# A change to a kernel

A Trainium2 kernel in Tile. Each change is traced through the code before it is run; then its result is given, and at the end why.

## The inputs

From the reference program:

~~~python
kernel_name = 'mk_conv_attn_hybrid_d4_conv_nchw128_1f9ecd'
~~~

The reference program's inputs, by name, type and shape:

~~~text
x: float32 [4, 128, 64, 64]
L0_conv_proj_w: float32 [128, 128]
L0_conv_in_proj_w: float32 [512, 128]
L0_conv_conv_w: float32 [256, 1, 4]
L0_conv_conv_b: float32 [256]
L0_conv_x_proj_w: float32 [40, 256]
L0_conv_dt_proj_w: float32 [256, 8]
L0_conv_dt_proj_b: float32 [256]
L0_conv_A_log: float32 [256, 16]
L0_conv_D: float32 [256]
L0_conv_out_proj_w: float32 [128, 256]
L1_conv_W_fc: float32 [128, 128]
L1_conv_b_fc: float32 [128]
L1_conv_gamma: float32 [128]
L1_conv_beta: float32 [128]
L2_attn_W: float32 [384, 128]
L2_attn_b: float32 [384]
L2_ffn_gate_w: float32 [64, 128]
L2_ffn_gate_b: float32 [64]
L2_ffn_weight1: float32 [64, 129, 512]
L2_ffn_weight2: float32 [64, 513, 128]
L3_attn_Wq: float32 [128, 128]
L3_attn_bq: float32 [128]
L3_attn_Wk: float32 [128, 128]
L3_attn_bk: float32 [128]
L3_attn_Wv: float32 [128, 128]
L3_attn_bv: float32 [128]
L3_ffn_gate_w: float32 [64, 128]
L3_ffn_gate_b: float32 [64]
L3_ffn_weight1: float32 [64, 129, 512]
L3_ffn_weight2: float32 [64, 513, 128]
~~~

## The kernel

This version passes the check below. Parts that the changes do not touch are left out, as marked.

~~~python
from contextlib import ExitStack
import concourse.bass as bass
import concourse.tile as tile
from concourse import mybir
from concourse._compat import with_exitstack
F32 = mybir.dt.float32
BF16 = mybir.dt.bfloat16
FP8 = mybir.dt.float8e4
AF = mybir.ActivationFunctionType
ALU = mybir.AluOpType
AX = mybir.AxisListType
PSUM = bass.MemoryType.PSUM
DRAM = bass.MemoryType.DRAM
P = 128
B = 4
C = 128
N = 4096
CH = 512
NCH = N // CH
NB = N // P
E = 64
HF = 512
TOPK = 8
def bc(ap, n):
    return ap.unsqueeze(1).to_broadcast([ap.shape[0], n, ap.shape[1]])
def bc_last(ap, n):
    return ap.unsqueeze(len(ap.shape)).to_broadcast([*ap.shape, n])
class Net:
    def __init__(self, tc, a):
        self.tc, self.nc, self.a = tc, tc.nc, a
    def setup(self, ctx):
# ... lines 32 to 35 left out
        self.ident = cst[:, 0:P]
        self.group = cst[:, P : 2 * P]
        self.causal = cst[:, 2 * P : 3 * P]
        self.notfirst = cst[:, 3 * P : 3 * P + 1]
        self.notlast = cst[:, 3 * P + 1 : 3 * P + 2]
        self.ones = k.tile([P, P], F32, tag="ones", name="ones")
        nc.vector.memset(self.ones, 1.0)
        self.mean_w = k.tile([P, P], F32, tag="meanw", name="mean_w")
        nc.vector.memset(self.mean_w, 1.0 / C)
        self.eps = k.tile([P, 1], F32, tag="eps", name="eps")
# ... lines 46 to 51 left out
    def transposed(self, psum, out, src):
        p, f = src.shape
        ps = psum.tile([P, CH], F32, tag="ps", name="ps_tr")
        self.nc.tensor.transpose(ps[:f, :p], src, self.ident[:p, :p])
        self.nc.vector.tensor_copy(out, ps[:f, :p])
    def layer0(self):
        nc, tc, a = self.nc, self.tc, self.a
        DS, DR, T = 16, 8, 1024
        NT = N // T
        with ExitStack() as ctx:
            wp = ctx.enter_context(tc.tile_pool(name="l0w", bufs=1))
            w2 = ctx.enter_context(tc.tile_pool(name="l0p", bufs=2))
            w3 = ctx.enter_context(tc.tile_pool(name="l0s", bufs=2))
            bcp = ctx.enter_context(tc.tile_pool(name="l0bc", bufs=4))
            dp = ctx.enter_context(tc.tile_pool(name="l0d", bufs=3, space=DRAM))
            ps = ctx.enter_context(tc.tile_pool(name="l0ps", bufs=4, space=PSUM))
# ... lines 68 to 76 left out
            with tc.tile_pool(name="l0t", bufs=2) as tp:
# ... lines 78 to 95 left out
                for h in range(2):
                    for j in range(4):
# ... lines 98 to 101 left out
                        pp = ps.tile([P, CH], F32, tag="ps", name="ps_w")
# ... lines 103 to 106 left out
                    pp = ps.tile([P, CH], F32, tag="ps", name="ps_w")
# ... lines 108 to 112 left out
            def before_scan(b, c):
                t0 = c * T
                xt = w2.tile([P, T + 3], F32, tag="xt", name="xt", bufs=3)
# ... lines 116 to 124 left out
                        pc = ps.tile([P, CH], F32, tag="ps", name="ps_c")
# ... lines 126 to 133 left out
                        pz = ps.tile([P, CH], F32, tag="ps", name="ps_z")
# ... lines 135 to 141 left out
                    px = ps.tile([P, CH], F32, tag="ps", name="ps_x")
# ... lines 143 to 148 left out
                sp = w3.tile([P, 2, T], F32, tag="sp", name="sp", bufs=1)
                for s in range(T // CH):
                    sl = slice(s * CH, (s + 1) * CH)
                    for h in range(2):
                        pd = ps.tile([P, CH], F32, tag="ps", name="ps_d")
# ... lines 154 to 162 left out
            def scan(b, c, xt, xc, zs, dl, dx, bcd):
                y = [yps.tile([P, T], F32, tag=f"y{h}", name=f"y{h}") for h in range(2)]
                for n in range(DS):
                    bt = bcp.tile([P, 2, T], F32, tag="bt", name="bt")
                    rows = bass.AP(
# ... lines 168 to 196 left out
                for s in range(T // CH):
                    sl = slice(s * CH, (s + 1) * CH)
                    po = ps.tile([P, CH], F32, tag="ps", name="ps_o")
# ... lines 200 to 204 left out
            todo = [(b, c) for b in range(B) for c in range(NT)]
            ready = before_scan(*todo[0])
            for nxt in [*todo[1:], None]:
                now = ready
                if nxt:
                    ready = before_scan(*nxt)
# ... lines 211 to 217 left out
    def layer1(self):
        nc, tc, a = self.nc, self.tc, self.a
        HALF = 16.0 * 16.0 / 4.0
        with ExitStack() as ctx:
            wp = ctx.enter_context(tc.tile_pool(name="l1w", bufs=1))
            tp = ctx.enter_context(tc.tile_pool(name="l1t", bufs=2))
            ps = ctx.enter_context(tc.tile_pool(name="l1ps", bufs=4, space=PSUM))
            gps = ctx.enter_context(tc.tile_pool(name="l1g", bufs=2, space=PSUM))
            wT = wp.tile([P, P], F32, tag="wT", name="wT")
# ... lines 227 to 240 left out
            pg = ps.tile([P, CH], F32, tag="ps", name="ps_gm")
# ... lines 242 to 246 left out
            pg = ps.tile([P, CH], F32, tag="ps", name="ps_gv")
            nc.tensor.matmul(pg[:, :B], self.group, nmr, start=True, stop=True)
            nc.scalar.activation(rstd, pg[:, :B], AF.Sqrt, bias=self.eps)
            nc.vector.reciprocal(rstd, rstd)
            nc.vector.scalar_tensor_tensor(nmr, gm, -1.0, rstd, ALU.mult, ALU.mult)
            stats = wp.tile([P, B, NCH, 6], F32, tag="stats1", name="stats1")
            for b in range(B):
                norm = lambda out, x: nc.scalar.activation(
                    out, x, AF.Identity, scale=rstd[:, b : b + 1], bias=nmr[:, b : b + 1]
                )
                xn = wp.tile([P, N], F32, tag="xn", name="xn")
                nc.sync.dma_start(xn, self.x1[b])
                norm(xn, xn)
                hb = wp.tile([P, N], F32, tag="u", name="hb")
                hc = tp.tile([P, NB], F32, tag="hc", name="hc")
                pc = ps.tile([P, CH], F32, tag="ps", name="ps_hc")
                for c in range(NCH):
                    sl = slice(c * CH, (c + 1) * CH)
                    sq = tp.tile([P, CH], F32, tag="ta", name="sq")
                    nc.scalar.activation(sq, xn[:, sl], AF.Square)
                    ph = ps.tile([P, CH], F32, tag="ps", name="ps_h")
                    nc.tensor.matmul(ph, self.ones, sq, start=True, stop=True)
                    nc.vector.tensor_scalar(hb[:, sl], ph, 0.5, -HALF, ALU.mult, ALU.add)
                    for v in range(CH // P):
                        nc.tensor.matmul(
                            pc[:, c * 4 + v : c * 4 + v + 1], sq[:, v * P : (v + 1) * P], self.ones[:, 0:1],
                            start=True, stop=True,
                        )
                nc.vector.tensor_scalar(hc, pc[:, :NB], 0.5, -HALF, ALU.mult, ALU.add)
                inc = wp.tile([P, NB, N], FP8, tag="inc", name="inc")
                deg = tp.tile([P, NB, 4], F32, tag="deg", name="deg", bufs=1)
                xs = wp.tile([P, NB, 3, P], BF16, tag="xs", name="xs")
                for v in range(NB):
                    for q in range(4):
                        pq = gps.tile([P, 2 * CH], F32, tag="g", name="ps_g")
                        for s in range(2):
                            sl = slice((2 * q + s) * CH, (2 * q + s + 1) * CH)
                            nc.tensor.matmul(
                                pq[:, s * CH : (s + 1) * CH], xn[:, v * P : (v + 1) * P], xn[:, sl],
                                start=True, stop=True,
                            )
                        sl = slice(2 * q * CH, 2 * (q + 1) * CH)
                        nc.vector.scalar_tensor_tensor(
                            inc[:, v, sl], pq, hc[:, v : v + 1], hb[:, sl], ALU.subtract, ALU.is_gt,
                            accum_out=deg[:, v, q : q + 1], saturate=False,
                        )
                    if v % 4 == 3:
                        pe = ps.tile([P, CH], F32, tag="ps", name="ps_e")
                        for i in range(4):
                            u = v - 3 + i
                            nc.tensor.matmul(
                                pe[:, i * P : (i + 1) * P], xn[:, u * P : (u + 1) * P], wT, start=True, stop=True
# ... lines 299 to 301 left out
                        nc.vector.tensor_tensor(xe, pe.rearrange("p (i c) -> p i c", c=P), bc(bfc, 4), ALU.add)
                        self.split3([xs[:, v - 3 : v + 1, k, :] for k in range(3)], xe, tmp)
                rdeg = tp.tile([P, NB], F32, tag="rdeg", name="rdeg")
                nc.vector.tensor_reduce(rdeg, deg, AX.X, ALU.add)
                nc.vector.tensor_scalar(rdeg, rdeg, 1.0, None, ALU.max)
                nc.vector.reciprocal(rdeg, rdeg)
                es = wp.tile([P, NB, 3, P], BF16, tag="u", name="es")
                for g in range(NB // 4):
                    ed = tp.tile([P, 4, P], F32, tag="ta", name="ed")
                    tmp = tp.tile([P, 4, P], F32, tag="tb", name="etmp")
                    for i in range(4):
                        e = 4 * g + i
                        pe = ps.tile([P, CH], F32, tag="ps", name="ps_ed")
                        for v in range(NB):
                            nc.tensor.matmul(
                                pe[:, : 3 * P], inc[:, v, e * P : (e + 1) * P],
                                xs[:, v, :, :].rearrange("p k c -> p (k c)"),
                                start=v == 0, stop=v == NB - 1,
                            )
                        nc.vector.tensor_reduce(
                            ed[:, i, :], pe[:, : 3 * P].rearrange("p (k c) -> p c k", c=P), AX.X, ALU.add
                        )
                        nc.vector.tensor_scalar(ed[:, i, :], ed[:, i, :], rdeg[:, e : e + 1], None, ALU.mult)
                    self.split3([es[:, 4 * g : 4 * g + 4, k, :] for k in range(3)], ed, tmp)
                for c in range(NCH):
                    sl = slice(c * CH, (c + 1) * CH)
# ... lines 328 to 330 left out
                    pr = ps.tile([P, CH], F32, tag="ps", name="ps_r")
                    for i in range(4):
                        dg = tp.tile([P, P], F32, tag="dg", name="dg")
                        nc.vector.tensor_scalar(dg, self.ident, rdeg[:, 4 * c + i : 4 * c + i + 1], None, ALU.mult)
                        nc.tensor.matmul(pr[:, i * P : (i + 1) * P], self.ones, dg, start=True, stop=True)
                    rb = tp.tile([P, CH], F32, tag="tb", name="rb")
                    nc.scalar.copy(rb, pr)
                    pv = ps.tile([P, CH], F32, tag="ps", name="ps_v")
                    for e in range(NB):
                        for k in range(3):
                            nc.tensor.matmul(
                                pv, es[:, e, k, :], inc[:, e, sl],
                                start=e == 0 and k == 0, stop=e == NB - 1 and k == 2,
                            )
                    nc.vector.tensor_tensor(rb, pv, rb, ALU.mult)
                    nc.vector.tensor_tensor(rb, rb, xr, ALU.add)
                    nc.vector.bn_stats(stats[:, b, c, :], rb)
                    nc.scalar.dma_start(self.hg[b][:, sl], rb)
            bn = self.bn
            nc.vector.bn_aggr(bn[:, 2:4], stats.rearrange("p b c s -> p (b c s)"))
            nc.scalar.activation(bn[:, 0:1], bn[:, 3:4], AF.Sqrt, bias=self.eps)
            nc.vector.reciprocal(bn[:, 0:1], bn[:, 0:1])
# ... lines 353 to 560 stand in the diff
                nc.sync.dma_start(gb[r * E : (r + 1) * E, :], a[f"{name}_gate_b"])
# ... lines 562 to 589 stand in the diff
                nc.vector.match_replace(ch, m8, lg, -3.0e38)
                nc.vector.tensor_tensor(ch, lg, ch, ALU.not_equal)
                nmax = tp.tile([P, 1], F32, tag="nmax", name="nmax")
                nc.vector.tensor_scalar(nmax, m8[:, 0:1], -1.0, None, ALU.mult)
# ... lines 594 to 678 stand in the diff
]
_ROWS = ["L1_conv_b_fc", "L3_attn_bk", "L3_attn_bv"]
_INS = [
    "L0_conv_proj_w", "L0_conv_in_proj_w", "L0_conv_x_proj_w", "L0_conv_dt_proj_w", "L0_conv_A_log",
    "L0_conv_out_proj_w", "L1_conv_W_fc", "L2_attn_W", "L2_ffn_gate_w", "L2_ffn_weight1", "L2_ffn_weight2",
    "L3_attn_Wq", "L3_attn_Wk", "L3_attn_Wv", "L3_ffn_gate_w", "L3_ffn_weight1", "L3_ffn_weight2",
]
def kernel(**inputs):
    import numpy as np
    import concourse.bacc as bacc
    from concourse.bass_utils import run_bass_kernel_spmd
    i = {k: np.asarray(v) for k, v in inputs.items()}
    given = {n: i[n] for n in _INS}
    given["x"] = i["x"].reshape(B, C, N)
    given["L0_conv_conv_w"] = i["L0_conv_conv_w"].reshape(256, 4)
    given.update({n: i[n].reshape(-1, 1) for n in _COLS})
    given.update({n: i[n].reshape(1, -1) for n in _ROWS})
    given["L2_attn_b_col"] = i["L2_attn_b"].reshape(-1, 1)
    given["L2_attn_b_row"] = i["L2_attn_b"].reshape(1, -1)
# ... lines 698 to 706 left out
    arrays, aps = {}, {}
    for n, v in given.items():
        arrays[f"in_{n}"] = np.ascontiguousarray(v)
        aps[n] = nc.dram_tensor(f"in_{n}", v.shape, mybir.dt.from_np(v.dtype), kind="ExternalInput").ap()
    out = nc.dram_tensor("out_0", (B, C, N), F32, kind="ExternalOutput").ap()
    with tile.TileContext(nc) as tc:
        tile_kernel(tc, aps, out)
    got = run_bass_kernel_spmd(nc, [arrays], core_ids=[0])
    return got.results[0]["out_0"].reshape(B, C, 64, 64)
~~~

## The check

Each version is built for the chip and then run in the instruction-level simulator with its race detector on. The run must end, and the outputs must be finite and agree with the reference within bounds. A version can fail by a data race, a semaphore race, a deadlock, NaN or inf, wrong values, a read of memory that it has not written, or a refusal by the build. The simulator fills memory that was never written with NaN and refuses most reads of bytes that still belong to an earlier tile. Tile gives a tile its slot at its first write; tiles of one tag take their slots in the order in which the code first writes them, while other ready work may be reordered; a deadlock over slots is found when the kernel is built.

## Change 1, to the kernel above

~~~diff
--- before.py
+++ after.py
@@ -353,208 +353,262 @@
             nc.vector.tensor_tensor(bn[:, 0:1], bn[:, 0:1], vec[:, 0:1], ALU.mult)
             nc.vector.tensor_tensor(bn[:, 1:2], bn[:, 2:3], bn[:, 0:1], ALU.mult)
             nc.vector.tensor_tensor(bn[:, 1:2], vec[:, 1:2], bn[:, 1:2], ALU.subtract)
+    def layers23(self, out):
+        nc, tc = self.nc, self.tc
+        with ExitStack() as ctx:
+            pool = lambda name, bufs, **kw: ctx.enter_context(tc.tile_pool(name=name, bufs=bufs, **kw))
+            xp = pool("X", 1)
+            self.X = xp.tile([P, B, NB, P], F32, tag="X", name="X")
+            self.st = xp.tile([P, B, NB, 6], F32, tag="st", name="st")
+            self.nrm = xp.tile([P, B, 2, NB], F32, tag="nrm", name="nrm")
+            self.wp = pool("w23", 1)
+            self.sp = pool("s23", 2)
+            self.ps = pool("ps23", 7, space=PSUM)
+            self.sps = pool("ps23s", 1, space=PSUM)
+            self.layer1_end()
+            self.attn2()
+            self.ffn("L2_ffn")
+            self.attn3()
+            self.ffn("L3_ffn", out)
+    def bank(self, name):
+        return self.ps.tile([P, CH], F32, tag="ps", name=name)
+    def token_stats(self, b, c):
+        nc = self.nc
+        for i in range(4 * c, 4 * c + 4):
+            nc.vector.bn_stats(self.st[:, b, i, :], self.X[:, b, i, :])
+        if c < NCH - 1:
+            return
+        me, qe, mo, qo = (self.st[:, b, :, k] for k in (1, 2, 4, 5))
+        r, m = self.nrm[:, b, 0, :], self.nrm[:, b, 1, :]
+        d = self.sp.tile([P, NB], F32, tag="lnd", name="lnd")
+        nc.vector.tensor_tensor(d, me, mo, ALU.subtract)
+        nc.vector.tensor_tensor(d, d, d, ALU.mult)
+        nc.vector.tensor_tensor(r, qe, qo, ALU.add)
+        nc.vector.scalar_tensor_tensor(r, d, C / 4.0, r, ALU.mult, ALU.add)
+        nc.vector.tensor_tensor(m, me, mo, ALU.add)
+        nc.scalar.activation(r, r, AF.Sqrt, scale=1.0 / C, bias=self.eps)
+        nc.vector.reciprocal(r, r)
+        nc.vector.scalar_tensor_tensor(m, m, -0.5, r, ALU.mult, ALU.mult)
+    def normed(self, b, c, xn):
+        nc = self.nc
+        for i in range(4):
+            j = 4 * c + i
+            nc.gpsimd.tensor_scalar(
+                xn[:, i, :], self.X[:, b, j, :], self.nrm[:, b, 0, j : j + 1], self.nrm[:, b, 1, j : j + 1],
+                ALU.mult, ALU.add,
+            )
+        pt = self.bank("ps_xnT")
+        for i in range(4):
+            nc.tensor.transpose(pt[:, i * P : (i + 1) * P], xn[:, i, :], self.ident)
+        xnT = self.sp.tile([P, CH], F32, tag="xnT", name="xnT")
+        nc.scalar.copy(xnT, pt)
+        return xnT
+    def weightT(self, out, src):
+        p, f = src.shape
+        pt = self.bank("ps_w")
+        self.nc.tensor.transpose(pt[:f, :p], src, self.ident[:p, :p])
+        self.nc.vector.tensor_copy(out, pt[:f, :p])
     def layer1_end(self):
         nc = self.nc
         with self.tc.tile_pool(name="l1e", bufs=3) as tp:
             for b in range(B):
-                for c in range(4):
-                    sl = slice(c * 1024, (c + 1) * 1024)
-                    o = tp.tile([P, 1024], F32, tag="o", name="o")
+                for c in range(0, NCH, 2):
+                    sl = slice(c * CH, (c + 2) * CH)
+                    o = tp.tile([P, 2 * CH], F32, tag="o", name="o")
                     nc.scalar.dma_start(o, self.hg[b][:, sl])
-                    x = tp.tile([P, 1024], F32, tag="x", name="x")
+                    x = tp.tile([P, 2 * CH], F32, tag="x", name="x")
                     nc.sync.dma_start(x, self.x1[b][:, sl])
                     nc.scalar.activation(o, o, AF.Silu, scale=self.bn[:, 0:1], bias=self.bn[:, 1:2])
-                    nc.vector.tensor_tensor(self.X[:, b, sl], x, o, ALU.add)
-    def layernorms(self, ps, tp, b, out):
-        nc, X = self.nc, self.X
-        ready = None
-        for c in range(NCH + 1):
-            now = ready
-            if c < NCH:
-                x, o = X[:, b, c * CH : (c + 1) * CH], out(c)
-                pm = ps.tile([P, CH], F32, tag="ln", name="ps_m")
-                nc.tensor.matmul(pm, self.mean_w, x, start=True, stop=True)
-                nc.vector.tensor_tensor(o, x, pm, ALU.subtract)
-                sq = tp.tile([P, CH], F32, tag="lnsq", name="lnsq")
-                nc.scalar.activation(sq, o, AF.Square)
-                pv = ps.tile([P, CH], F32, tag="ln", name="ps_var")
-                nc.tensor.matmul(pv, self.mean_w, sq, start=True, stop=True)
-                sd = tp.tile([P, CH], F32, tag="lnsd", name="lnsd")
-                nc.scalar.activation(sd, pv, AF.Sqrt, bias=self.eps)
-                ready = o, sd
-            if now:
-                o, sd = now
-                nc.vector.reciprocal(sd, sd)
-                nc.vector.tensor_tensor(o, o, sd, ALU.mult)
-                yield c - 1
+                    for s in range(2):
+                        pt = self.bank("ps_x")
+                        for i in range(4):
+                            cs = slice(s * CH + i * P, s * CH + (i + 1) * P)
+                            os = slice(i * P, (i + 1) * P)
+                            nc.tensor.matmul(
+                                pt[:, os], x[:, cs], self.ident, is_transpose=True, start=i == 0, stop=False
+                            )
+                            nc.tensor.matmul(
+                                pt[:, os], o[:, cs], self.ident, is_transpose=True, start=False, stop=i == 3
+                            )
+                        nc.scalar.copy(
+                            self.X[:, b, 4 * (c + s) : 4 * (c + s) + 4, :].rearrange("p i c -> p (i c)"), pt
+                        )
+                        self.token_stats(b, c + s)
     def attn2(self):
-        nc, tc, a, X = self.nc, self.tc, self.a, self.X
+        nc, tc, a, X, ps = self.nc, self.tc, self.a, self.X, self.ps
         with ExitStack() as ctx:
             wp = ctx.enter_context(tc.tile_pool(name="a2w", bufs=1))
-            xp = ctx.enter_context(tc.tile_pool(name="a2x", bufs=2))
             tp = ctx.enter_context(tc.tile_pool(name="a2t", bufs=2))
             sp = ctx.enter_context(tc.tile_pool(name="a2s", bufs=6))
-            ps = ctx.enter_context(tc.tile_pool(name="a2ps", bufs=2, space=PSUM))
-            nps = ctx.enter_context(tc.tile_pool(name="a2n", bufs=1, space=PSUM))
             wT = wp.tile([P, 3, P], F32, tag="wT", name="wT2")
             w = wp.tile([P, 3, P], F32, tag="w", name="w2")
             nc.sync.dma_start(w, a["L2_attn_W"].rearrange("(k p) c -> p k c", p=P))
             for k in range(3):
-                self.transposed(ps, wT[:, k, :], w[:, k, :])
-            bqk = wp.tile([P, 2], F32, tag="bqk", name="bqk")
+                self.weightT(wT[:, k, :], w[:, k, :])
+            bias = wp.tile([P, 3, 2], F32, tag="bqk", name="bqk")
             for k in range(2):
-                nc.sync.dma_start(bqk[:, k : k + 1], a["L2_attn_b_col"][k * P : (k + 1) * P, :])
-            bkv = wp.tile([P, 2 * P], F32, tag="bkv", name="bkv")
-            nc.sync.dma_start(bkv, a["L2_attn_b_row"][:, P:].to_broadcast([P, 2 * P]))
-            for b in range(B):
-                xn = xp.tile([P, N], F32, tag="xn", name="xn2")
-                for _ in self.layernorms(ps, tp, b, lambda c: xn[:, c * CH : (c + 1) * CH]):
-                    pass
-                qT = wp.tile([P, N], F32, tag="qT", name="qT")
-                kT = wp.tile([P, N], F32, tag="kT", name="kT")
-                for c in range(NCH):
-                    sl = slice(c * CH, (c + 1) * CH)
-                    for k, out in enumerate((qT, kT)):
-                        pp = ps.tile([P, CH], F32, tag="ps", name="ps_qk")
-                        nc.tensor.matmul(pp, wT[:, k, :], xn[:, sl], start=True, stop=True)
-                        ex = tp.tile([P, CH], F32, tag="ex", name="ex")
-                        nc.vector.tensor_scalar(ex, pp, bqk[:, k : k + 1], 0.0, ALU.add, ALU.min)
-                        nc.scalar.activation(out[:, sl], pp, AF.Relu, bias=bqk[:, k : k + 1])
-                        nc.scalar.activation(ex, ex, AF.Exp)
-                        nc.vector.tensor_tensor(out[:, sl], out[:, sl], ex, ALU.add)
-                kv = wp.tile([P, NB, 2, P], F32, tag="kv", name="kv")
-                for j in range(0, NB, 2):
-                    pp = ps.tile([P, 2, 2, P], F32, tag="ps", name="ps_kv")
+                nc.sync.dma_start(bias[:, 0, k : k + 1], a["L2_attn_b_col"][k * P : (k + 1) * P, :])
+            nc.vector.tensor_scalar(bias[:, 1, :], bias[:, 0, :], -1.0, None, ALU.mult)
+            nc.vector.tensor_scalar(bias[:, 2, :], bias[:, 0, :], 1.0, None, ALU.add)
+            bv = wp.tile([P, P], F32, tag="bv", name="bv")
+            nc.sync.dma_start(bv, a["L2_attn_b_row"][:, 2 * P :].to_broadcast([P, P]))
+            v1s = [wp.tile([P, 4, P + 1], F32, tag=f"v1_{i}", name=f"v1_{i}") for i in range(3)]
+            for t in v1s:
+                nc.vector.memset(t[:, :, P : P + 1], 1.0)
+            def front(b, c):
+                xn = tp.tile([P, 4, P], F32, tag="xn", name="xn2")
+                xnT = self.normed(b, c, xn)
+                qk = []
+                for k in range(2):
+                    pp = self.bank("ps_qk")
+                    nc.tensor.matmul(pp, wT[:, k, :], xnT, start=True, stop=True)
+                    ex = tp.tile([P, CH], F32, tag="ex", name="ex")
+                    nc.scalar.activation(ex, pp, AF.Relu, scale=-1.0, bias=bias[:, 1, k : k + 1])
+                    nc.scalar.activation(ex, ex, AF.Exp, scale=-1.0)
+                    o = tp.tile([P, CH], F32, tag=f"qk{k}", name=f"qk{k}")
+                    nc.vector.scalar_tensor_tensor(o, pp, bias[:, 2, k : k + 1], ex, ALU.add, ALU.max)
+                    qk.append(o)
+                v1 = v1s[(b * NCH + c) % 3]
+                pv = self.bank("ps_v")
+                for i in range(4):
+                    nc.tensor.matmul(
+                        pv[:, i * P : (i + 1) * P], xnT[:, i * P : (i + 1) * P], wT[:, 2, :], start=True, stop=True
+                    )
+                nc.vector.tensor_tensor(v1[:, :, 0:P], pv.rearrange("p (i c) -> p i c", c=P), bc(bv, 4), ALU.add)
+                pk = self.bank("ps_kT")
+                for i in range(4):
+                    cs = slice(i * P, (i + 1) * P)
+                    nc.tensor.transpose(pk[:, cs], qk[1][:, cs], self.ident)
+                kt = tp.tile([P, CH], F32, tag="kt", name="kt")
+                nc.scalar.copy(kt, pk)
+                return *qk, v1, kt
+            state = {}
+            def back(b, c, qT, kT, v1, kt):
+                if c == 0:
+                    state["ps"] = self.sps.tile([P, P + 1], F32, tag="S", name="ps_S")
+                pa = self.bank("ps_a")
+                for i in range(4):
+                    cs = slice(i * P, (i + 1) * P)
+                    nc.tensor.matmul(pa[:, cs], kT[:, cs], qT[:, cs], start=True, stop=True)
+                AT = tp.tile([P, 4, P], F32, tag="AT", name="AT")
+                nc.vector.tensor_tensor(AT, pa.rearrange("p (i c) -> p i c", c=P), bc(self.causal, 4), ALU.mult)
+                for h in range(2):
+                    pn = self.bank("ps_n")[:, : 2 * (P + 1)].rearrange("p (i c) -> p i c", i=2)
                     for i in range(2):
-                        nc.tensor.matmul(
-                            pp[:, i, :, :].rearrange("p k c -> p (k c)"), xn[:, (j + i) * P : (j + i + 1) * P],
-                            wT[:, 1:3, :].rearrange("p k c -> p (k c)"), start=True, stop=True,
-                        )
-                    out = kv[:, j : j + 2, :, :].rearrange("p i k c -> p i (k c)")
-                    nc.vector.tensor_tensor(out, pp.rearrange("p i k c -> p i (k c)"), bc(bkv, 2), ALU.add)
-                    ex = tp.tile([P, 2, P], F32, tag="exk", name="exk")
-                    nc.vector.tensor_scalar(ex, kv[:, j : j + 2, 0, :], 0.0, None, ALU.min)
-                    nc.scalar.activation(ex, ex, AF.Exp)
-                    nc.vector.scalar_tensor_tensor(
-                        kv[:, j : j + 2, 0, :], kv[:, j : j + 2, 0, :], 0.0, ex, ALU.max, ALU.add
-                    )
-                S = None
-                for g in range(NB // 4):
-                    pa = ps.tile([P, 4, P], F32, tag="pa", name="ps_a")
-                    for i in range(4):
-                        cs = slice((4 * g + i) * P, (4 * g + i + 1) * P)
-                        nc.tensor.matmul(pa[:, i, :], kT[:, cs], qT[:, cs], start=True, stop=True)
-                    AT = tp.tile([P, 4, P], F32, tag="AT", name="AT")
-                    nc.vector.tensor_tensor(AT, pa, bc(self.causal, 4), ALU.mult)
-                    pn = nps.tile([P, CH], F32, tag="pn", name="ps_n")
-                    pd = nps.tile([P, CH], F32, tag="pd", name="ps_den")
-                    for i in range(4):
-                        j = 4 * g + i
-                        cs, os = slice(j * P, (j + 1) * P), slice(i * P, (i + 1) * P)
-                        for out, now, k in ((pn, kv[:, j, 1, :], 0), (pd, self.ones, 1)):
-                            nc.tensor.matmul(out[:, os], now, AT[:, i, :], start=True, stop=S is None)
-                            if S is not None:
-                                nc.tensor.matmul(out[:, os], S[:, k, :], qT[:, cs], start=False, stop=True)
-                        if j == NB - 1:
-                            continue
-                        pk = ps.tile([P, 2, P], F32, tag="ps", name="ps_s")
-                        nc.tensor.matmul(pk[:, 0, :], kv[:, j, 0, :], kv[:, j, 1, :], start=True, stop=True)
-                        nc.tensor.matmul(pk[:, 1, :], kv[:, j, 0, :], self.ones, start=True, stop=True)
-                        S, old = sp.tile([P, 2, P], F32, tag="S", name="S"), S
-                        if old is None:
-                            nc.vector.tensor_copy(S, pk)
-                        else:
-                            nc.vector.tensor_tensor(S, old, pk, ALU.add)
-                    rd = tp.tile([P, CH], F32, tag="rd", name="rd")
-                    nc.vector.tensor_scalar(rd, pd, 1e-6, None, ALU.add)
+                        j = 4 * c + 2 * h + i
+                        cs = slice((2 * h + i) * P, (2 * h + i + 1) * P)
+                        nc.tensor.matmul(pn[:, i, :], AT[:, 2 * h + i, :], v1[:, 2 * h + i, :], start=i == 0, stop=False)
+                        if j > 0:
+                            nc.tensor.matmul(pn[:, i, :], qT[:, cs], state["S"], start=False, stop=i == 1)
+                        if j < NB - 1:
+                            nc.tensor.matmul(state["ps"], kt[:, cs], v1[:, 2 * h + i, :], start=j == 0, stop=True, skip_group_check=True)
+                            S = sp.tile([P, P + 1], F32, tag="S", name="S")
+                            nc.scalar.copy(S, state["ps"])
+                            state["S"] = S
+                    rd = tp.tile([P, 2, 1], F32, tag="rd", name="rd")
+                    nc.vector.tensor_scalar(rd, pn[:, :, P : P + 1], 1e-6, None, ALU.add)
                     nc.vector.reciprocal(rd, rd)
-                    nc.vector.tensor_tensor(rd, pn, rd, ALU.mult)
-                    sl = slice(g * CH, (g + 1) * CH)
-                    nc.vector.tensor_tensor(X[:, b, sl], X[:, b, sl], rd, ALU.add)
+                    for i in range(2):
+                        x = X[:, b, 4 * c + 2 * h + i, :]
+                        nc.vector.scalar_tensor_tensor(x, pn[:, i, 0:P], rd[:, i, :], x, ALU.mult, ALU.add)
+                self.token_stats(b, c)
+            self.pipelined(front, back)
+    def pipelined(self, front, back):
+        todo = [(b, c) for b in range(B) for c in range(NCH)]
+        ready = front(*todo[0])
+        for k, (b, c) in enumerate(todo):
+            now = ready
+            if k + 1 < len(todo):
+                ready = front(*todo[k + 1])
+            back(b, c, *now)
     def attn3(self):
         nc, tc, a, X = self.nc, self.tc, self.a, self.X
-        BS = 256
-        NW = N // BS
+        NW = N // 256
         scale = float(C) ** -0.5
         with ExitStack() as ctx:
             wp = ctx.enter_context(tc.tile_pool(name="a3w", bufs=1))
-            xp = ctx.enter_context(tc.tile_pool(name="a3x", bufs=2))
             tp = ctx.enter_context(tc.tile_pool(name="a3t", bufs=2))
-            ps = ctx.enter_context(tc.tile_pool(name="a3ps", bufs=2, space=PSUM))
+            kp = ctx.enter_context(tc.tile_pool(name="a3k", bufs=4))
             wT = wp.tile([P, 3, P], F32, tag="wT", name="wT3")
             for k, n in enumerate("qkv"):
                 w = tp.tile([P, P], F32, tag="w", name="w3")
                 nc.sync.dma_start(w, a[f"L3_attn_W{n}"])
-                self.transposed(ps, wT[:, k, :], w)
+                self.weightT(wT[:, k, :], w)
             bq = wp.tile([P, 1], F32, tag="bq", name="bq")
             nc.sync.dma_start(bq, a["L3_attn_bq"])
             bkv = wp.tile([P, 2, P], F32, tag="bkv", name="bkv3")
             for k, n in enumerate("kv"):
                 nc.sync.dma_start(bkv[:, k, :], a[f"L3_attn_b{n}"].to_broadcast([P, P]))
-            for b in range(B):
-                xn = xp.tile([P, N], F32, tag="xn", name="xn3")
-                qT = xp.tile([P, N], F32, tag="qT", name="qT3")
-                for c in self.layernorms(ps, tp, b, lambda c: xn[:, c * CH : (c + 1) * CH]):
-                    sl = slice(c * CH, (c + 1) * CH)
-                    pp = ps.tile([P, CH], F32, tag="ps", name="ps_q")
-                    nc.tensor.matmul(pp, wT[:, 0, :], xn[:, sl], start=True, stop=True)
-                    nc.scalar.activation(qT[:, sl], pp, AF.Identity, bias=bq)
-                kv = wp.tile([P, NB, 2, P], F32, tag="kv", name="kv3")
-                ke = wp.tile([P, NB, P], F32, tag="ke", name="ke")
-                for j in range(0, NB, 2):
-                    pp = ps.tile([P, 2, 2, P], F32, tag="ps", name="ps_kv3")
+            chunks = {}
+            def front(b, c):
+                xn = tp.tile([P, 4, P], F32, tag="xn", name="xn3")
+                xnT = self.normed(b, c, xn)
+                pp = self.bank("ps_q")
+                nc.tensor.matmul(pp, wT[:, 0, :], xnT, start=True, stop=True)
+                qT = kp.tile([P, CH], F32, tag="qT", name="qT3")
+                nc.scalar.activation(qT, pp, AF.Identity, bias=bq)
+                kv = kp.tile([P, 4, 2, P], F32, tag="kv", name="kv3")
+                ke = kp.tile([P, 4, P], F32, tag="ke", name="ke")
+                for h in range(2):
+                    pp = self.bank("ps_kv")
                     for i in range(2):
+                        cs = slice((2 * h + i) * P, (2 * h + i + 1) * P)
                         nc.tensor.matmul(
-                            pp[:, i, :, :].rearrange("p k c -> p (k c)"), xn[:, (j + i) * P : (j + i + 1) * P],
+                            pp[:, i * 2 * P : (i + 1) * 2 * P], xnT[:, cs],
                             wT[:, 1:3, :].rearrange("p k c -> p (k c)"), start=True, stop=True,
                         )
                     nc.vector.tensor_tensor(
-                        kv[:, j : j + 2, :, :].rearrange("p i k c -> p i (k c)"),
-                        pp.rearrange("p i k c -> p i (k c)"),
-                        bc(bkv.rearrange("p k c -> p (k c)"), 2), ALU.add,
+                        kv[:, 2 * h : 2 * h + 2, :, :].rearrange("p i k c -> p i (k c)"),
+                        pp.rearrange("p (i c) -> p i c", i=2), bc(bkv.rearrange("p k c -> p (k c)"), 2), ALU.add,
                     )
-                    for i, m in enumerate((self.notfirst, self.notlast)):
-                        nc.vector.tensor_scalar(ke[:, j + i, :], kv[:, j + i, 0, :], m, None, ALU.mult)
-                for g in range(NW // 4):
-                    pm = ps.tile([P, 4, P], F32, tag="pm", name="ps_win")
-                    for i in range(4):
-                        n = 4 * g + i
-                        terms = [(kv[:, 2 * n, 0, :], 2 * n), (kv[:, 2 * n + 1, 0, :], 2 * n + 1)]
-                        if n > 0:
-                            terms += [(ke[:, 2 * n - 2, :], 2 * n - 2), (kv[:, 2 * n - 1, 0, :], 2 * n - 1)]
-                        if n < NW - 1:
-                            terms += [(kv[:, 2 * n + 2, 0, :], 2 * n + 2), (ke[:, 2 * n + 3, :], 2 * n + 3)]
-                        for t, (kk, j) in enumerate(terms):
-                            nc.tensor.matmul(
-                                pm[:, i, :], kk, kv[:, j, 1, :], start=t == 0, stop=t == len(terms) - 1
-                            )
-                    M = tp.tile([P, 4, P], F32, tag="M", name="M")
-                    nc.scalar.activation(M, pm, AF.Copy, scale=scale)
-                    for h in range(2):
-                        po = ps.tile([P, CH], F32, tag="po", name="ps_o3")
-                        for i in range(2):
-                            n = 4 * g + 2 * h + i
-                            nc.tensor.matmul(
-                                po[:, i * BS : (i + 1) * BS], M[:, 2 * h + i, :], qT[:, n * BS : (n + 1) * BS],
-                                start=True, stop=True,
-                            )
-                        sl = slice((2 * g + h) * CH, (2 * g + h + 1) * CH)
-                        nc.vector.tensor_tensor(X[:, b, sl], X[:, b, sl], po, ALU.add)
+                for i, m in enumerate((self.notfirst, self.notlast)):
+                    nc.scalar.activation(ke[:, i::2, :], kv[:, i::2, 0, :], AF.Copy, scale=m)
+                chunks[b, c] = qT, kv, ke
+                return ()
+            def window(b, n):
+                kv = lambda j: chunks[b, j // 4][1][:, j % 4, :, :]
+                terms = [(kv(j)[:, 0, :], kv(j)[:, 1, :]) for j in (2 * n, 2 * n + 1)]
+                ends = ((2 * n - 1, 2 * n - 2), (2 * n + 2, 2 * n + 3))
+                for whole, cut in [ends[0]] * (n > 0) + [ends[1]] * (n < NW - 1):
+                    terms.append((kv(whole)[:, 0, :], kv(whole)[:, 1, :]))
+                    terms.append((chunks[b, cut // 4][2][:, cut % 4, :], kv(cut)[:, 1, :]))
+                pm = self.bank("ps_win")[:, :P]
+                for t, (kk, vv) in enumerate(terms):
+                    nc.tensor.matmul(pm, kk, vv, start=t == 0, stop=t == len(terms) - 1)
+                M = tp.tile([P, P], F32, tag="M", name="M", bufs=4)
+                nc.scalar.activation(M, pm, AF.Copy, scale=scale)
+                return M
+            def back(b, c):
+                for n in ([2 * c - 1] if c else []) + [2 * c] + ([NW - 1] if c == NCH - 1 else []):
+                    M = window(b, n)
+                    k = n // 2
+                    qT = chunks[b, k][0]
+                    po = self.bank("ps_o3")[:, : 2 * P]
+                    for i in range(2):
+                        r = 2 * (n % 2) + i
+                        nc.tensor.matmul(
+                            po[:, i * P : (i + 1) * P], qT[:, r * P : (r + 1) * P], M, start=True, stop=True
+                        )
+                    x = X[:, b, 2 * n : 2 * n + 2, :].rearrange("p i c -> p (i c)")
+                    nc.vector.tensor_tensor(x, x, po, ALU.add)
+                    if n % 2:
+                        self.token_stats(b, n // 2)
+            def back_(b, c):
+                back(b, c)
+            self.pipelined(front, back_)
     def ffn(self, name, out=None):
         nc, tc, a, X = self.nc, self.tc, self.a, self.X
         EG = 4
-        HG = 16
+        Q = 32
         with ExitStack() as ctx:
             wp = ctx.enter_context(tc.tile_pool(name="fw", bufs=1))
             big = ctx.enter_context(tc.tile_pool(name="fb", bufs=2))
             tp = ctx.enter_context(tc.tile_pool(name="ft", bufs=2))
-            ew = ctx.enter_context(tc.tile_pool(name="fe", bufs=2))
-            ps = ctx.enter_context(tc.tile_pool(name="fps", bufs=2, space=PSUM))
-            aps = ctx.enter_context(tc.tile_pool(name="fa", bufs=1, space=PSUM))
+            ew = ctx.enter_context(tc.tile_pool(name="fe", bufs=6))
             gw = wp.tile([E, P], F32, tag="gw", name="gw")
             nc.sync.dma_start(gw, a[f"{name}_gate_w"])
             gwT = wp.tile([P, E], F32, tag="gwT", name="gwT")
-            self.transposed(ps, gwT, gw)
+            self.weightT(gwT, gw)
             gb = wp.tile([P, 1], F32, tag="gb", name="gb")
             b2 = wp.tile([P, P], F32, tag="b2", name="b2")
             for r in range(2):
@@ -562,28 +616,22 @@
                 nc.sync.dma_start(b2[r * E : (r + 1) * E, :], a[f"{name}_weight2"][:, HF, :])
             b1 = wp.tile([E, HF], F32, tag="b1", name="b1")
             nc.sync.dma_start(b1, a[f"{name}_weight1"][:, C, :])
-            b1T = wp.tile([P, E, 4], F32, tag="b1T", name="b1T")
+            b1T = wp.tile([P, 4, E], F32, tag="b1T", name="b1T")
             for c in range(4):
-                self.transposed(ps, b1T[:, :, c], b1[:, c * P : (c + 1) * P])
-            pooled = wp.tile([P, E, B], F32, tag="pooled", name="pooled")
+                self.weightT(b1T[:, c, :], b1[:, c * P : (c + 1) * P])
+            pooled = wp.tile([P, E, Q], F32, tag="pooled", name="pooled")
+            nc.gpsimd.memset(pooled, 0.0)
             route = []
             for p in range(B // 2):
                 lg = big.tile([P, N], F32, tag="lg", name="lg")
-                xts = []
-                for r in range(2):
-                    b, rows = 2 * p + r, slice(r * E, (r + 1) * E)
-                    xt = big.tile([P, NB, P], F32, tag="xt", name="xt")
-                    xts.append(xt)
-                    xns = [tp.tile([P, CH], F32, tag="xn", name="xnf", bufs=3) for _ in range(NCH)]
-                    for c in self.layernorms(ps, tp, b, lambda c: xns[c]):
-                        sl, xn = slice(c * CH, (c + 1) * CH), xns[c]
-                        pl = ps.tile([P, CH], F32, tag="ps", name="ps_l")
-                        nc.tensor.matmul(pl[rows, :], gwT, xn, start=True, stop=True)
-                        nc.scalar.activation(lg[rows, sl], pl[rows, :], AF.Identity, bias=gb[rows, :])
-                        pt = ps.tile([P, 4, P], F32, tag="tr", name="ps_t")
-                        for i in range(4):
-                            nc.tensor.transpose(pt[:, i, :], xn[:, i * P : (i + 1) * P], self.ident)
-                        nc.vector.tensor_copy(xt[:, 4 * c : 4 * c + 4, :], pt)
+                xts = [wp.tile([P, NB, P], F32, tag=f"xt{r}", name=f"xt{r}") for r in range(2)]
+                for c in range(NCH):
+                    sl = slice(c * CH, (c + 1) * CH)
+                    xnT = [self.normed(2 * p + r, c, xts[r][:, 4 * c : 4 * c + 4, :]) for r in range(2)]
+                    pl = self.bank("ps_l")
+                    for r in range(2):
+                        nc.tensor.matmul(pl[r * E : (r + 1) * E, :], gwT, xnT[r], start=True, stop=True)
+                    nc.scalar.activation(lg[:, sl], pl, AF.Identity, bias=gb)
                 m8 = tp.tile([P, TOPK], F32, tag="m8", name="m8")
                 nc.vector.max(m8, lg)
                 ch = wp.tile([P, N], F32, tag="ch", name="ch")
@@ -594,85 +642,113 @@
                 den = tp.tile([P, 1], F32, tag="den", name="den")
                 nc.scalar.activation(lg, lg, AF.Exp, bias=nmax, accum_out=den)
                 nc.vector.reciprocal(den, den)
-                nc.vector.scalar_tensor_tensor(lg, lg, den, ch, ALU.mult, ALU.mult)
                 route.append(lg)
-                pp = [aps.tile([P, E], F32, tag=f"pp{r}", name=f"ps_p{r}") for r in range(2)]
+                pp = self.sps.tile([P, 2, E], F32, tag="S", name="ps_pool")
                 for c in range(NCH):
-                    pt = ps.tile([P, 4, P], F32, tag="tr", name="ps_rt")
+                    sl = slice(c * CH, (c + 1) * CH)
+                    nc.vector.scalar_tensor_tensor(lg[:, sl], lg[:, sl], den, ch[:, sl], ALU.mult, ALU.mult)
+                    pt = self.bank("ps_rt")
                     for i in range(4):
-                        nc.tensor.transpose(pt[:, i, :], lg[:, (4 * c + i) * P : (4 * c + i + 1) * P], self.ident)
+                        nc.tensor.transpose(
+                            pt[:, i * P : (i + 1) * P], lg[:, (4 * c + i) * P : (4 * c + i + 1) * P], self.ident
+                        )
                     rt = tp.tile([P, 4, P], F32, tag="rt", name="rt")
-                    nc.scalar.copy(rt, pt)
+                    nc.scalar.copy(rt, pt.rearrange("p (i c) -> p i c", i=4))
                     for i in range(4):
                         j = 4 * c + i
                         for r in range(2):
                             nc.tensor.matmul(
-                                pp[r], xts[r][:, j, :], rt[:, i, r * E : (r + 1) * E],
-                                start=j == 0, stop=j == NB - 1,
-                            )
-                for r in range(2):
-                    nc.vector.tensor_copy(pooled[:, :, 2 * p + r], pp[r])
+                                pp[:, r, :], xts[r][:, j, :], rt[:, i, r * E : (r + 1) * E],
+                                start=j == 0 and r == 0, stop=j == NB - 1 and r == 1,
+                            )
+                nc.vector.tensor_copy(pooled[:, :, 2 * p : 2 * p + 2].rearrange("p e r -> p r e"), pp)
             outT = wp.tile([P, B, E], F32, tag="outT", name="outT")
-            for g in range(E // HG):
-                ph = ps.tile([P, HG, 4, B], F32, tag="ps", name="ps_h")
-                for q in range(HG // EG):
-                    e0 = g * HG + q * EG
-                    w1 = ew.tile([P, EG, HF], F32, tag="w1", name="w1")
-                    nc.sync.dma_start(w1, a[f"{name}_weight1"][e0 : e0 + EG, 0:C, :].rearrange("e d h -> d e h"))
+            for g in range(E // EG):
+                e0 = g * EG
+                w1, w2 = [], []
+                for k in range(0, EG, 2):
+                    w = ew.tile([P, 2, HF], F32, tag="w", name="w1")
+                    nc.sync.dma_start(w, a[f"{name}_weight1"][e0 + k : e0 + k + 2, 0:C, :].rearrange("e d h -> d e h"))
+                    w1 += [w[:, 0, :], w[:, 1, :]]
+                for k in range(0, EG, 2):
+                    w = ew.tile([P, 2, 4, P], F32, tag="w", name="w2f")
+                    for i in range(2):
+                        nc.gpsimd.dma_start(
+                            w[:, i, :, :],
+                            a[f"{name}_weight2"][e0 + k + i, 0:HF, :].rearrange("(c p) o -> p c o", p=P),
+                        )
+                    w2 += [w[:, 0, :, :], w[:, 1, :, :]]
+                ph = self.bank("ps_h")
+                for i in range(EG):
+                    nc.tensor.matmul(
+                        ph[i * Q : (i + 1) * Q, :], pooled[:, e0 + i, :], w1[i], start=True, stop=True,
+                        tile_position=(0, i * Q),
+                    )
+                h = tp.tile([P, CH], F32, tag="h", name="h")
+                nc.scalar.copy(h, ph)
+                pt = self.bank("ps_hT")
+                for c in range(4):
+                    nc.tensor.transpose(pt[:, c * P : (c + 1) * P], h[:, c * P : (c + 1) * P], self.ident)
+                hT = tp.tile([P, 4, EG, Q], F32, tag="hT", name="hT")
+                for c in range(4):
+                    nc.vector.tensor_tensor(
+                        hT[:, c, :, :], pt[:, c * P : (c + 1) * P].rearrange("p (i q) -> p i q", i=EG),
+                        bc_last(b1T[:, c, e0 : e0 + EG], Q), ALU.add,
+                    )
+                nc.scalar.activation(hT, hT, AF.Gelu)
+                po = self.bank("ps_eo")[:, :P]
+                for c in range(4):
                     for i in range(EG):
-                        for c in range(4):
-                            nc.tensor.matmul(
-                                ph[:, q * EG + i, c, :], w1[:, i, c * P : (c + 1) * P], pooled[:, e0 + i, :],
-                                start=True, stop=True,
-                            )
-                h = tp.tile([P, HG, 4, B], F32, tag="h", name="h")
-                nc.vector.tensor_tensor(
-                    h.rearrange("p e c b -> p (e c) b"), ph.rearrange("p e c b -> p (e c) b"),
-                    bc_last(b1T[:, g * HG : (g + 1) * HG, :].rearrange("p e c -> p (e c)"), B), ALU.add,
+                        nc.tensor.matmul(
+                            po[i * Q : (i + 1) * Q, :], hT[:, c, i, :], w2[i][:, c, :], start=c == 0, stop=c == 3,
+                            tile_position=(0, i * Q),
+                        )
+                eo = tp.tile([P, P], F32, tag="eo", name="eo")
+                nc.scalar.copy(eo, po)
+                pt = self.bank("ps_oT")
+                nc.tensor.transpose(pt[:, :P], eo, self.ident)
+                nc.vector.tensor_copy(
+                    outT[:, :, e0 : e0 + EG], pt[:, :P].rearrange("p (i q) -> p q i", q=Q)[:, 0:B, :]
                 )
-                nc.scalar.activation(h, h, AF.Gelu)
-                po = ps.tile([P, HG, B], F32, tag="tr", name="ps_eo")
-                for q in range(HG // EG):
-                    e0 = g * HG + q * EG
-                    w2 = ew.tile([P, EG, 4, P], F32, tag="w2", name="w2f")
-                    for i in range(EG):
-                        nc.gpsimd.dma_start(
-                            w2[:, i, :, :], a[f"{name}_weight2"][e0 + i, 0:HF, :].rearrange("(c p) o -> p c o", p=P)
-                        )
-                    for i in range(EG):
-                        for c in range(4):
-                            nc.tensor.matmul(
-                                po[:, q * EG + i, :], w2[:, i, c, :], h[:, q * EG + i, c, :],
-                                start=c == 0, stop=c == 3,
-                            )
-                nc.vector.tensor_copy(outT[:, :, g * HG : (g + 1) * HG], po.rearrange("p e b -> p b e"))
             for p in range(B // 2):
-                pt = ps.tile([P, P], F32, tag="tr", name="ps_ot")
-                nc.tensor.transpose(pt, outT[:, 2 * p : 2 * p + 2, :].rearrange("p b e -> p (b e)"), self.ident)
+                pt = self.bank("ps_ot")
+                nc.tensor.transpose(
+                    pt[:, :P], outT[:, 2 * p : 2 * p + 2, :].rearrange("p b e -> p (b e)"), self.ident
+                )
                 ob = tp.tile([P, P], F32, tag="ob", name="ob")
-                nc.vector.tensor_tensor(ob, pt, b2, ALU.add)
+                nc.vector.tensor_tensor(ob, pt[:, :P], b2, ALU.add)
                 for r in range(2):
                     b, rows = 2 * p + r, slice(r * E, (r + 1) * E)
                     for c in range(NCH):
                         sl = slice(c * CH, (c + 1) * CH)
-                        po = ps.tile([P, CH], F32, tag="ps", name="ps_f")
-                        nc.tensor.matmul(po, ob[rows, :], route[p][rows, sl], start=True, stop=True)
-                        nc.vector.tensor_tensor(X[:, b, sl], X[:, b, sl], po, ALU.add)
-                        if out is not None:
-                            nc.sync.dma_start(out[b, :, sl], X[:, b, sl])
+                        po = self.bank("ps_f")
+                        if out is None:
+                            for i in range(4):
+                                j = 4 * c + i
+                                nc.tensor.matmul(
+                                    po[:, i * P : (i + 1) * P], route[p][rows, j * P : (j + 1) * P], ob[rows, :],
+                                    start=True, stop=True,
+                                )
+                            x = X[:, b, 4 * c : 4 * c + 4, :].rearrange("p i c -> p (i c)")
+                            nc.vector.tensor_tensor(x, x, po, ALU.add)
+                            self.token_stats(b, c)
+                        else:
+                            nc.tensor.matmul(po, ob[rows, :], route[p][rows, sl], start=True, stop=False)
+                            for i in range(4):
+                                nc.tensor.matmul(
+                                    po[:, i * P : (i + 1) * P], X[:, b, 4 * c + i, :], self.ident,
+                                    is_transpose=True, start=False, stop=i == 3,
+                                )
+                            y = tp.tile([P, CH], F32, tag="rt", name="y")
+                            (nc.scalar.copy if c % 2 else nc.vector.tensor_copy)(y, po)
+                            nc.sync.dma_start(out[b, :, sl], y)
 @with_exitstack
 def tile_kernel(ctx: ExitStack, tc: tile.TileContext, a, out):
     net = Net(tc, a)
     net.setup(ctx)
     net.layer0()
     net.layer1()
-    xp = ctx.enter_context(tc.tile_pool(name="X", bufs=1))
-    net.X = xp.tile([P, B, N], F32, tag="X", name="X")
-    net.layer1_end()
-    net.attn2()
-    net.ffn("L2_ffn")
-    net.attn3()
-    net.ffn("L3_ffn", out)
+    net.layers23(out)
 _COLS = [
     "L0_conv_conv_b", "L0_conv_dt_proj_b", "L0_conv_D", "L1_conv_gamma", "L1_conv_beta",
     "L3_attn_bq", "L2_ffn_gate_b", "L3_ffn_gate_b",
~~~

### Trace

1. The diff in order.
 - `layers23` adds pools X, w23, s23, ps23 (7 banks) and ps23s (1 bank), with tiles `X` [P,B,NB,P], `st` and `nrm`.
 - `bank`, `token_stats`, `normed`, `weightT` are new helpers (tags ps, lnd, xnT).
 - `layer1_end` becomes token-major, using accumulating transposes. `layernorms` goes.
 - `attn2` becomes front/back with a running state in PSUM tag S, tiles `v1_0..2`, and a ones column.
 - `attn3` uses a `chunks` dictionary and kp tags qT, kv, ke with four slots.
 - `ffn` widens `pooled` to 32 columns, packs experts by `tile_position`, changes tags, and adds X to the result in PSUM.
 - `tile_kernel` calls `layers23`.

2. PSUM count. Tag ps takes 7 banks and tag S takes one, 8 in all. `layer0` and `layer1` open their PSUM pools inside their own ExitStack, so those are closed. S holds [P,129] (516 bytes) or [P,2,64] (512 bytes); both fit one 2 KiB bank.

3. Does `layer1_end` sum x and o correctly? For i=0, x is written with `start=i == 0`, clearing the bank's bits; o follows with start=False and adds. For i=1 to 3, x finds clear bits in its 128 columns and overwrites, then o adds. The Trainium skill's PSUM page limits "never accumulates" to transposes of 1- or 2-byte elements and says an fp32 transpose sets the bits. These are fp32, so the written-bits rule gives x.T + o.T. One scalar copy then writes four blocks of `X`; c=0,2,4,6 with s=0,1 covers blocks 0 to 31.

4. Statistics. `bn_stats` fills `st[:, b, i, :]`, and the derived numbers are formed only at c=7, after all 32 blocks. With 64 even and 64 odd elements, the total squared deviation is qe+qo+d²·64·64/128, and C/4 is 32. Scaling by 1/128 gives the variance; m becomes -(me+mo)/2·r. That rests on slots 1,2,4,5 being mean and summed square, the six-value record layout; `layer1` shows only that width. `normed` reads SBUF on GpSimd, no PSUM.
 Could `nrm` be overwritten too early? In `pipelined`, front(b,7) precedes back(b,6), and the overwrite comes in back(b,7). Every reader of that b is earlier in the code, and Tile's write-after-read tracking holds the update.

5. `attn2` feature map: `ex` = exp(-relu(-x)) = exp(min(x,0)); the output is max(pp+b+1, ex). For x>0 it is x+1; for x<0 it is exp(x). This matches elu+1. All three rows of `bias` are written before use: row 0 by two DMAs, rows 1 and 2 by VectorE.

6. `attn2` state. At b, j=0: pn[:,0] takes only the local term, with start; S-bank gets start=True and is copied to SBUF `S`. At j=1: pn[:,1] has clear bits and overwrites, then adds qT·S from j=0 with stop. The S-bank matmul has start=False, adding to the same bank after its copy; that write waits for the copy. At j=14 the S-bank matmul does the same. At j=31 no state update occurs, and the last S (j=30) is used. The next b's tile needs S after the j=30 copy, already earlier in the code: no cycle. The bits of S-bank are untouched by pn, which lives in other banks. `skip_group_check=True` stands on the matmul that continues after a stop.

7. `attn2` shapes and slots. pn is 2·129=258 columns of 512. kt [token, c] as stationary and v1 [token,129] give [c,129]; column 128 is the denominator because `memset(t[:, :, P : P + 1], 1.0)` is never overwritten by the 0:P write. Tags qk0, qk1, kt have two slots, with front(k+1) and back(k) live: two. v1 rotates by three. Transient banks are each evacuated by one or a few instructions, so seven suffice without a waiting ring.

8. `attn3` windows. back(b,c) runs n=2c-1 and 2c, plus 15 at c=7. For c=3: n=5 needs blocks 10,11,9,8,12,13; n=6 needs 12,13,11,10,14,15. Only chunks 2 and 3 appear, while front has added chunk 4: three of four kp slots. c=0 uses blocks 0 to 3; n=15 uses 30,31,29,28. `ke[:, i::2, :]` applies notfirst to even and notlast to odd blocks, and cut is 2n-2 (even) or 2n+3 (odd), as in the old terms. qT offset r=2(n%2)+i covers four blocks. Token statistics follow each odd n, in chunks 0 to 7. AF.Copy with the [P,1] scale m is legal: the skill's ScalarE page allows a per-partition scale operand.

9. `ffn` space, bytes per partition.
 - wp: 512+256+32+512+2048+1024+8192+32768+16384+1024=62752.
 - fb 32768. ft: 192+4096+4096+4096+1024+1024=14528. fe 6·4096=24576.
 - X pool 65536+3072+1024=69632; s23 4096+256=4352.
 Sum 208608. Printed constants are 386·4=1544 (rounded 1568), 512, 512 and small vectors: about 2.7 KB, giving some 211300 against about 212,800. The old ffn gives 22816+65536+21696+32768+65536=208352, so growth is 256 bytes. The unseen setup lines add an unknown amount, so the total is not final, but nothing printed exceeds the limit.

10. `ffn` pooling. pp starts only at j=0, r=0; r=1 finds clear bits in columns 64 to 127 and overwrites, later j add. Stop is on the last. The copy writes pooled columns 0:2 then 2:4, after a memset that covers all 32 columns, so the padding is zero. xt0/xt1 have one slot; p=1 writes wait for p=0's pooling, which depends on nothing later. Both lg tiles stay live as routes, in two slots.

11. Expert packing. Each `pooled[:, e0+i, :]` is [128,32] against [128,512], landing on partitions 32i to 32i+31 with column tile 32i. Each start clears only its own quadrant by the skill's PSUM zero-region rule, so the interleaved c,i loop of `po` keeps its sums. All four quadrants are written before `h` and `eo` copies. hT order (c,i,q) matches the bias [c,e] and w2 chunk c; `outT` takes q=0 to 3. Weight slots: four of six in use per g.

12. Last layer. `po` gets ob·route with start, setting all 512 columns; four fp32 transposes of X add with start=False and stop at i=3. For r=1 the first uses rows 64 to 127 and the second all rows. Could row tiles collide in one bank? The full-array transpose shares those rows with the 64-row matmul, and the skill's collision concerns different tiles of one tiling mode; this is not such a pair. The y copy waits for the group. With `out is None`, route as stationary gives token-major results, matching X.

13. Weighing. No certain fault appears. The riskiest new access is the fp32 accumulating transpose in steps 3 and 12; it closes by the start flags and the written bits. Smaller risks are the SBUF margin and builder checks on `tile_position` at partition 96. The forecast is a pass.

Verdict before the run: it passes the check (chance of passing: 77 in 100).

### Result

The version passed the check.

## Why change 1 passed

A near version was refused by the build:

~~~text
ValueError: Not enough space for pool "fe" with 48 kb per partition, max_allocated=0 in MemoryType.SB. There was 24.78125 kb per partition left
  Pool allocated at kernel.py:607
  line 783, in kernel: tile_kernel(tc, aps, out)
~~~

From that version to this one (the hunks that bear on the fault; 4 others are left out):

~~~diff
--- before.py
+++ after.py
@@ -605,5 +605,5 @@
             big = ctx.enter_context(tc.tile_pool(name="fb", bufs=2))
             tp = ctx.enter_context(tc.tile_pool(name="ft", bufs=2))
-            ew = ctx.enter_context(tc.tile_pool(name="fe", bufs=3))
+            ew = ctx.enter_context(tc.tile_pool(name="fe", bufs=6))
             gw = wp.tile([E, P], F32, tag="gw", name="gw")
             nc.sync.dma_start(gw, a[f"{name}_gate_w"])
@@ -625,5 +625,5 @@
             for p in range(B // 2):
                 lg = big.tile([P, N], F32, tag="lg", name="lg")
-                xts = [big.tile([P, NB, P], F32, tag="xt", name="xt") for _ in range(2)]
+                xts = [wp.tile([P, NB, P], F32, tag=f"xt{r}", name=f"xt{r}") for r in range(2)]
                 for c in range(NCH):
                     sl = slice(c * CH, (c + 1) * CH)
@@ -666,15 +666,21 @@
             for g in range(E // EG):
                 e0 = g * EG
-                w1 = ew.tile([P, EG, HF], F32, tag="w1", name="w1")
-                nc.sync.dma_start(w1, a[f"{name}_weight1"][e0 : e0 + EG, 0:C, :].rearrange("e d h -> d e h"))
-                w2 = ew.tile([P, EG, 4, P], F32, tag="w2", name="w2f")
-                for i in range(EG):
-                    nc.gpsimd.dma_start(
-                        w2[:, i, :, :], a[f"{name}_weight2"][e0 + i, 0:HF, :].rearrange("(c p) o -> p c o", p=P)
-                    )
+                w1, w2 = [], []
+                for k in range(0, EG, 2):
+                    w = ew.tile([P, 2, HF], F32, tag="w", name="w1")
+                    nc.sync.dma_start(w, a[f"{name}_weight1"][e0 + k : e0 + k + 2, 0:C, :].rearrange("e d h -> d e h"))
+                    w1 += [w[:, 0, :], w[:, 1, :]]
+                for k in range(0, EG, 2):
+                    w = ew.tile([P, 2, 4, P], F32, tag="w", name="w2f")
+                    for i in range(2):
+                        nc.gpsimd.dma_start(
+                            w[:, i, :, :],
+                            a[f"{name}_weight2"][e0 + k + i, 0:HF, :].rearrange("(c p) o -> p c o", p=P),
+                        )
+                    w2 += [w[:, 0, :, :], w[:, 1, :, :]]
                 ph = self.bank("ps_h")
                 for i in range(EG):
                     nc.tensor.matmul(
-                        ph[i * Q : (i + 1) * Q, :], pooled[:, e0 + i, :], w1[:, i, :], start=True, stop=True,
+                        ph[i * Q : (i + 1) * Q, :], pooled[:, e0 + i, :], w1[i], start=True, stop=True,
                         tile_position=(0, i * Q),
                     )
@@ -732,7 +738,7 @@
                                 nc.tensor.matmul(
                                     po[:, i * P : (i + 1) * P], X[:, b, 4 * c + i, :], self.ident,
-                                    is_transpose=True, start=False, stop=True,
+                                    is_transpose=True, start=False, stop=i == 3,
                                 )
-                            y = tp.tile([P, CH], F32, tag="y", name="y", bufs=4)
+                            y = tp.tile([P, CH], F32, tag="rt", name="y")
                             (nc.scalar.copy if c % 2 else nc.vector.tensor_copy)(y, po)
                             nc.sync.dma_start(out[b, :, sl], y)
~~~

The place that was too tight in the near version is SBUF in `ffn`. The near version kept two tags in `fe`, `w1` and `w2`, each EG·HF·4 = 8192 bytes, with `bufs=3`: 2·8192·3 = 49152 bytes, the 48 kb that the message names, against 24.78125 kb (25376 bytes) left. This version puts two-expert tiles of 2·512·4 = 4096 bytes under one tag `w` with `bufs=6`: 24576 bytes, 800 below that remainder. Four of the six slots serve one group of four experts. The deciding rule, that a pool reserves slots times tile size for each tag, comes from the code and the message.

Moving `xts` from `big` to `wp` leaves its 32768 bytes unchanged. `y` had its own tag with `bufs=4`, 8192 bytes, but only when `out` is given. The message does not say which `ffn` call failed; likely `L2_ffn`, where no `y` is made. If so, the separate `y` would still have overrun the 800 spare bytes in `L3_ffn` (not run); tag `rt` now holds it.

Values hold because a PSUM bank in which several column pieces accumulate clears its bits once: `start=i == 0` in the transposes of `layer1_end` and in `pn`, and `start=j == 0 and r == 0` in pooling. The stop edits had no run showing a failure without them.

The trace in hindsight. The forecast was right. Step 9 decided it: its 208608 bytes recount correctly, `fe` being 6·4096 = 24576. Step 9 counted "about 2.7 KB" from the printed constants and left the unseen setup lines open. If the refusal came in `L2_ffn` and the limit is about 212,800, the message gives 212,800 − 25376 − 184032, about 3,400 bytes, so 800 spare. The pass settles the space doubt and, in the simulator, the accumulating fp32 transposes and `tile_position` at partition 96. Step 4 assumed the `bn_stats` layout; the correct values bear it out. Step 12's argument about row tiles on a chip stays not run.

To carry over. When a change retiles streamed weights in a nearly full SBUF, multiply tile bytes by slots for every tag of each pool, including tags made only on one call's branch, and compare with the space left.
